# A change to a kernel

A Trainium2 kernel in Tile for eight cores. Each change is traced through the code before it is run; then its result is given, and at the end why.

## The inputs

From the reference program:

~~~python
kernel_name = 'mk_seq_preln_d2_jaxref_r8_026ea9'
~~~

The reference program's inputs, by name, type and shape, before any split over the cores:

~~~text
L0_attn_x: bfloat16 [2, 1024, 128]
L0_attn_W_Q: bfloat16 [16, 64, 128]
L0_attn_b_Q: bfloat16 [16, 64]
L0_attn_W_K: bfloat16 [16, 64, 128]
L0_attn_b_K: bfloat16 [16, 64]
L0_attn_W_V: bfloat16 [16, 64, 128]
L0_attn_b_V: bfloat16 [16, 64]
L0_attn_W_O: bfloat16 [16, 128, 64]
L0_attn_b_O: bfloat16 [128]
L0_ffn_wg_red: bfloat16 [16, 128]
L0_ffn_wg: bfloat16 [8, 16]
L0_ffn_w1: bfloat16 [8, 128, 512]
L0_ffn_b1: bfloat16 [8, 512]
L0_ffn_w2: bfloat16 [8, 512, 128]
L0_ffn_b2: bfloat16 [8, 128]
L1_attn_fc1_w: bfloat16 [128, 128]
L1_attn_fc1_b: bfloat16 [128]
L1_attn_in_proj_w: bfloat16 [512, 128]
L1_attn_conv_w: bfloat16 [256, 4]
L1_attn_conv_b: bfloat16 [256]
L1_attn_x_proj_w: bfloat16 [40, 256]
L1_attn_dt_proj_w: bfloat16 [256, 8]
L1_attn_dt_proj_b: bfloat16 [256]
L1_attn_A_log: bfloat16 [256, 16]
L1_attn_D: bfloat16 [256]
L1_attn_out_proj_w: bfloat16 [128, 256]
L1_attn_fc2_w: bfloat16 [128, 128]
L1_attn_fc2_b: bfloat16 [128]
L1_ffn_gate_w: bfloat16 [8, 128]
L1_ffn_gate_b: bfloat16 [8]
L1_ffn_rms_w: bfloat16 [8]
L1_ffn_w1: bfloat16 [8, 128, 256]
L1_ffn_b1: bfloat16 [8, 256]
L1_ffn_w2: bfloat16 [8, 256, 128]
L1_ffn_b2: bfloat16 [8, 128]
~~~

## The kernel

This version passes the check below. Parts that the changes do not touch are left out, as marked.

~~~python
import ml_dtypes
import numpy as np
import concourse.bass as bass
from concourse import mybir
BF = mybir.dt.bfloat16
F32 = mybir.dt.float32
I32 = mybir.dt.int32
AF = mybir.ActivationFunctionType
ALU = mybir.AluOpType
AX = mybir.AxisListType
ET = mybir.EngineType
G8 = [list(range(8))]
# ... lines 13 to 23 left out
def _consts():
    bf = ml_dtypes.bfloat16
    ident = np.eye(128, dtype=np.float32)
# ... lines 27 to 35 left out
    blk = np.zeros((4, 512), np.float32)
    for j in range(4):
        blk[j, j * 128 : j * 128 + 128] = 1.0
    return dict(
        ident=ident.astype(bf), identf=ident, sel=sel2.astype(bf), red=red.astype(bf),
        hmask=np.repeat(np.eye(4, dtype=np.float32), 32, 0).astype(bf),
        ineg=ineg.astype(bf), blk=blk.astype(bf),
    )
def kernel(tc, ins, outs):
    nc = tc.nc
    V, S, P, T, SP = nc.vector, nc.scalar, nc.gpsimd, nc.tensor, nc.sync
    I = {k.replace("L0_", "a_").replace("L1_", "b_"): v[(slice(None),) * len(v.shape)] for k, v in ins.items()}
    cst = {k: nc.inline_tensor(v, name="k_" + k) for k, v in _consts().items()}
    with (
        tc.sbuf_pool(name="w", bufs=1) as W,
        tc.sbuf_pool(name="wk", bufs=2) as K,
        tc.psum_pool(name="ps", bufs=2) as PS,
# ... lines 53 to 55 left out
    ):
        def big(name="big", dt=F32):
            return PS.tile([128, 1024], dt, tag="big", bufs=2, name=name)
        def acc(name="acc"):
            return PS.tile([128, 512], F32, tag="acc", bufs=1, name=name)
        def sm(name="sm", dt=F32):
            return PS.tile([128, 512 if dt == F32 else 1024], dt, tag="sm", bufs=3, name=name)
        def wt(shape, dt, name):
            return W.tile(shape, dt, name=name)
        ones = wt([128, 128], BF, "ones")
        V.memset(ones[:], 1.0)
        def warm(n, kind=None):
            wp = (kind or sm)("warm")
            for _ in range(n):
                T.matmul(wp[:, 0:512].rearrange("p (a b) -> p a b", a=4), lhsT=ones[:], rhs=ones[:].unsqueeze(1).to_broadcast([128, 4, 128]), start=True, stop=True)
        apid = S.partition_id()
        xb = wt([128, 2, 128], BF, "xb")
        for i in range(2):
            own = S.snap((apid % 4) * 256 + i * 128)
            S.dma_start(out=xb[:, i, :], in_=I["a_attn_x"][0, bass.ds(own, 128), :])
        xs_ = [wt([128, 2, 128], BF, f"xs{j}") for j in range(4)]
        def load_x(j):
            SP.dma_start(out=xs_[j][:], in_=I["a_attn_x"][0, j * 256 : j * 256 + 256, :].rearrange("(p i) d -> p i d", p=128))
# ... lines 79 to 81 left out
        SP.dma_start(out=wk[:], in_=I["a_attn_W_K"].rearrange("(a h) (k two) d -> (h k) a (two d)", a=4, two=2))
        SP.dma_start(out=wq[:], in_=I["a_attn_W_Q"].rearrange("(a h) (k two) d -> (h k) a (two d)", a=4, two=2))
        ident = wt([128, 128], BF, "ident")
        SP.dma_start(out=ident[:], in_=cst["ident"][:, :])
        load_x(1)
        S.preload_act_table_set("natural_log_exp_and_others")
        bq = wt([4, 128, 2], BF, "bq")
        P.dma_start(out=bq[:], in_=I["a_attn_b_Q"].rearrange("(a h) (k two) -> a (h k) two", a=4, two=2))
        wv = wt([128, 8, 128], BF, "wv")
        SP.dma_start(out=wv[:], in_=I["a_attn_W_V"].rearrange("h k d -> (h k) d").rearrange("(p a) d -> p a d", a=8))
# ... lines 92 to 97 left out
        SP.dma_start(out=identf[:], in_=cst["identf"][:, :])
        wo = wt([128, 16, 64], BF, "wo")
        SP.dma_start(out=wo[:], in_=I["a_attn_W_O"].rearrange("h d k -> d h k"))
        bv = wt([8, 128], BF, "bv")
        SP.dma_start(out=bv[:], in_=I["a_attn_b_V"].rearrange("(a h) k -> a (h k)", h=2))
        bo = wt([1, 128], BF, "bo")
        SP.dma_start(out=bo[:], in_=I["a_attn_b_O"].unsqueeze(0))
        wgr = wt([16, 128], BF, "wgr")
        SP.dma_start(out=wgr[:], in_=I["a_ffn_wg_red"][:, :])
        wg = wt([8, 16], BF, "wg")
        SP.dma_start(out=wg[:], in_=I["a_ffn_wg"][:, :])
        blk = wt([128, 512], BF, "blk")
        b1r = wt([128, 4, 128], BF, "b1r")
        c1r = wt([128, 2, 128], BF, "c1r")
        for t in (blk, b1r, c1r):
            V.memset(t[:], 0.0)
        b1v = I["a_ffn_b1"].rearrange("e h -> (e h)").rearrange("(a o j p) -> o j a p", a=4, o=2, j=4)
        c1v = I["b_ffn_b1"].rearrange("e h -> (e h)").rearrange("(a o j p) -> o j a p", a=2, o=2, j=4)
        for o in range(2):
            SP.dma_start(out=blk[64 * o : 64 * o + 4, :], in_=cst["blk"][:, :])
            SP.dma_start(out=b1r[64 * o : 64 * o + 4], in_=b1v[o])
        b2 = wt([8, 128], BF, "b2")
        SP.dma_start(out=b2[:], in_=I["a_ffn_b2"][:, :])
        w1 = [wt([128, 2, 512], BF, f"w1_{e}") for e in range(4)]
        w2 = [wt([128, 8, 128], BF, f"w2_{e}") for e in range(4)]
        for e in range(4):
            SP.dma_start(out=w1[e][:], in_=I["a_ffn_w1"][2 * e : 2 * e + 2].rearrange("e d h -> d e h"))
            SP.dma_start(out=w2[e][:], in_=I["a_ffn_w2"][2 * e : 2 * e + 2].rearrange("e (t p) d -> p (e t) d", p=128))
# ... lines 126 to 131 left out
        for j in range(4):
            o = SP.snap(((pid + j) % 4) * 64)
            rows = slice((j % 2) * 64, (j % 2) * 64 + 64)
            cols = slice(j * 64, j * 64 + 64)
            SP.dma_start(out=inpx[rows, j // 2, :], in_=I["b_attn_in_proj_w"][bass.ds(o, 64), :])
            SP.dma_start(out=cwb[:, cols, :], in_=I["b_attn_conv_w"][bass.ds(o, 64), :].unsqueeze(0).to_broadcast([128, 64, 4]))
            SP.dma_start(out=cw5[0:4, cols], in_=I["b_attn_conv_w"][bass.ds(o, 64), :].rearrange("c w -> w c"))
            SP.dma_start(out=convb[:, cols], in_=I["b_attn_conv_b"][bass.ds(o, 64)].unsqueeze(0))
            SP.dma_start(out=xpw[:, 64 + j * 64 : 128 + j * 64], in_=I["b_attn_x_proj_w"][:, bass.ds(o, 64)])
            if j == 3:
                SP.dma_start(out=xpw[:, 0:64], in_=I["b_attn_x_proj_w"][:, bass.ds(o, 64)])
        inpz = wt([64, 128], BF, "inpz")
        oz = SP.snap((pid % 4) * 64 + 256)
        SP.dma_start(out=inpz[:], in_=I["b_attn_in_proj_w"][bass.ds(oz, 64), :])
        fc1 = wt([128, 128], BF, "fc1")
        SP.dma_start(out=fc1[:], in_=I["b_attn_fc1_w"][:, :])
        fc1b = wt([128, 1], BF, "fc1b")
# ... lines 149 to 156 stand in the diff
            SP.dma_start(out=alog[64 * n : 64 * n + 64, :], in_=I["b_attn_A_log"][:, :])
            SP.dma_start(out=dD16[64 * n : 64 * n + 64, :], in_=I["b_attn_D"].unsqueeze(1))
        sel = wt([128, 8, 128], BF, "sel")
        SP.dma_start(out=sel[:], in_=cst["sel"][:, :].rearrange("p (k f) -> p k f", k=8))
        ineg = wt([5, 4], BF, "ineg")
        SP.dma_start(out=ineg[:], in_=cst["ineg"][:, :])
        red = wt([128, 8, 64], BF, "red")
        SP.dma_start(out=red[:], in_=cst["red"][:, :].rearrange("p (k f) -> p k f", k=8))
        outp = wt([128, 256], BF, "outp")
        SP.dma_start(out=outp[:], in_=I["b_attn_out_proj_w"][:, :])
        fc2 = wt([128, 128], BF, "fc2")
        SP.dma_start(out=fc2[:], in_=I["b_attn_fc2_w"][:, :])
        fc2b = wt([1, 128], BF, "fc2b")
        SP.dma_start(out=fc2b[:], in_=I["b_attn_fc2_b"].unsqueeze(0))
        gw = wt([8, 128], BF, "gw")
        SP.dma_start(out=gw[:], in_=I["b_ffn_gate_w"][:, :])
        gb = wt([1, 8], BF, "gb")
        SP.dma_start(out=gb[:], in_=I["b_ffn_gate_b"].unsqueeze(0))
        rw16 = wt([1, 8], BF, "rw16")
        SP.dma_start(out=rw16[:], in_=I["b_ffn_rms_w"].unsqueeze(0))
        for o in range(2):
            SP.dma_start(out=c1r[64 * o : 64 * o + 4], in_=c1v[o])
        c2 = wt([8, 128], BF, "c2")
        SP.dma_start(out=c2[:], in_=I["b_ffn_b2"][:, :])
        v1w = wt([128, 8, 256], BF, "v1w")
        SP.dma_start(out=v1w[:], in_=I["b_ffn_w1"].rearrange("e d h -> d e h"))
        v2w = wt([128, 16, 128], BF, "v2w")
        SP.dma_start(out=v2w[:], in_=I["b_ffn_w2"].rearrange("e (t p) d -> p (e t) d", p=128))
        eps = wt([128, 1], F32, "eps")
# ... lines 186 to 193 stand in the diff
        V.memset(f1b5[:], 0.0)
        e4 = wt([1, 5], BF, "e4")
        V.memset(e4[:], 0.0)
        V.memset(e4[:, 4:5], 1.0)
        yz = wt([64, 2, 1024], BF, "yz")
        P.memset(yz[:], 0.0)
        mhalf = wt([128, 2], F32, "mhalf")
        P.memset(mhalf[:], -0.5)
        vpid = V.partition_id()
        vb = V.snap(vpid // 4)
        tpid = T.partition_id()
        tb = T.snap(tpid // 4)
        eidx = wt([128, 8], F32, "eidx")
        for e in range(8):
            P.memset(eidx[:, e : e + 1], float(8 - e))
        def stats(src, n, name):
            st = K.tile([128, n, 6], F32, name=name + "st", tag=f"lnst{n}")
            mv = K.tile([128, n, 2], F32, name=name + "mv", tag=f"lnmv{n}", bufs=4)
# ... lines 212 to 216 left out
        def rstd_act(mv, n, name):
            rs = K.tile([128, n], F32, name=name + "rs", tag=f"lnrs{n}", bufs=4)
            S.activation(out=rs[:], in_=mv[:, :, 1], func=AF.Ln, bias=eps[:])
            S.activation(out=rs[:], in_=rs[:], func=AF.Exp, scale=-0.5)
            return rs
        def rstd(v, n, name, e=1e-5):
            rs = K.tile([128, n], F32, name=name + "rp", tag=f"lnrp{n}", bufs=4)
# ... lines 224 to 226 left out
        def run(*lists):
            lists = [list(x) for x in lists]
            while any(lists):
                for x in lists:
                    if x:
                        x.pop(0)()
# ... lines 233 to 238 left out
        def make_m():
            mps = [big("mp"), big("mp")]
            for a in range(4):
                for two in range(2):
                    for h in range(4):
# ... lines 244 to 246 left out
                        T.matmul(mps[h // 2][:, o : o + 128], lhsT=wq[r, a, c], rhs=wk[r, a, c], start=(two == 0), stop=(two == 1),
                                 tile_position=(32 * h, 0), skip_group_check=True)
            return mps
        def evac_m(mps, a0, a1):
            for g in range(2):
                S.copy(M[:].rearrange("p (a h) d -> p h a d", h=4)[:, 2 * g : 2 * g + 2, a0:a1],
# ... lines 253 to 255 left out
        class Ln1:
# ... lines 257 to 277 left out
            def tr(self, i=None):
                self.tp = sm("tp", BF)
                for k in range(2) if i is None else (i,):
                    T.transpose(self.tp[:, k * 128 : k * 128 + 128], self.xn[:, k, :], ident[:])
            def copy(self, eng, i=None):
                c = slice(0, 256) if i is None else slice(i * 128, i * 128 + 128)
                (S.copy if eng is S else V.tensor_copy)(self.dst[:, c], self.tp[:, c])
        Yall = wt([128, 32, 128], BF, "Yall")
        def make_y(i):
# ... lines 287 to 290 left out
            V.tensor_add(Yall[:, 4 * i : 4 * i + 4, :], yp[:].rearrange("p (h q) -> p h q", h=4), cb[:, 4 * hq : 4 * hq + 4].unsqueeze(2).to_broadcast([128, 4, 128]))
# ... lines 292 to 301 left out
        warm(5)
# ... lines 303 to 312 left out
        for two in range(2):
            T.transpose(bp[:, two * 4 : two * 4 + 4], bq[:, :, two], ident[0:4, 0:4])
# ... lines 315 to 318 left out
        V.tensor_tensor(out=bqb[:], in0=bqT[:].unsqueeze(3).to_broadcast([128, 2, 4, 4]), in1=hmask[:].unsqueeze(1).unsqueeze(1).to_broadcast([128, 2, 4, 4]), op=ALU.mult)
        xn1[0].copy(V)
        wp = acc("wvp")
        wp = wp[:].bitcast(BF)
        for a in range(8):
            T.transpose(wp[:, a * 128 : a * 128 + 128], wv[:, a, :], ident[:])
# ... lines 325 to 336 left out
        warm(3)
        S.copy(wvT[:].rearrange("d (p a) -> d a p", a=8), wp.rearrange("d (a p) -> d a p", a=8))
# ... lines 339 to 343 left out
        flg = wt([1, 1], I32, "flg")
        fs = wt([128, 32], F32, "fs")
        msq = []
        def flag_a():
            for a in range(2):
                m = K.tile([128, 8, 128], F32, name="msq", tag="dA", bufs=4)
                P.tensor_mul(m[:], M[:, 8 * a : 8 * a + 8, :], M[:, 8 * a : 8 * a + 8, :])
                msq.append(m)
        def flag_b(a):
            V.reduce_sum(fs[:, 4 * a : 4 * a + 4], msq[a // 2][:, 4 * (a % 2) : 4 * (a % 2) + 4, :], axis=AX.X)
        def flag_c():
            V.tensor_scalar_mul(fs[:, 0:16], fs[:, 0:16], 1.0 / M_LIM)
            V.scalar_tensor_tensor(out=fs[:, 16:32], in0=cb[:], scalar=1.0 / C_LIM, in1=cb[:], op0=ALU.mult, op1=ALU.mult)
        def flag_d():
            fp = sm("fp")
# ... lines 359 to 365 stand in the diff
        def prep_wo(i):
            wp = sm("wop", BF)
            for a in range(4):
                T.transpose(wp[:, a * 128 : a * 128 + 128], wo[:, 8 * i + 2 * a : 8 * i + 2 * a + 2, :].rearrange("p h k -> p (h k)"), ident[:])
            if i == 0:
                T.transpose(wp[:, 512:520], bv[:], ident[0:8, 0:8])
            V.tensor_copy(woT[:, 4 * i : 4 * i + 4].rearrange("p a d -> p (a d)"), wp[:, 0:512])
            if i == 0:
                V.tensor_copy(bvT[:], wp[:, 512:520])
        ccol = wt([128, 1], BF, "ccol")
        def prep_crow_a():
            cp = sm("cp")
            for a in range(8):
                T.matmul(cp[:, 0:1], lhsT=woT[:, a, :], rhs=bvT[:, a : a + 1], start=(a == 0), stop=(a == 7))
            V.tensor_copy(ccol[:], cp[:, 0:1])
        def prep_crow_b():
            cp = sm("cpr")
            T.matmul(cp[0:1, 0:128], lhsT=ccol[:], rhs=ident[:], start=True, stop=False)
            T.matmul(cp[0:1, 0:128], lhsT=ones[0:1, 0:1], rhs=bo[:], start=False, stop=True)
# ... lines 385 to 417 left out
        def prep_conv_a():
            V.tensor_copy(f1b5[:, 0:4], fc1b[:].to_broadcast([128, 4]))
            mp = sm("inpT", BF)
            for ct in range(2):
                T.transpose(mp[:, ct * 128 : ct * 128 + 128], inpx[:, ct, :], ident[:])
            T.transpose(mp[:, 256:320], inpz[:], ident[0:64, 0:64])
            V.tensor_copy(inpT[:], mp[:, 0:256])
            V.tensor_copy(zT[:], mp[:, 256:320])
        def prep_conv_b():
            mp = sm("WxTp")
            T.matmul(mp[:, 0:256], lhsT=fc1[:], rhs=inpT[:], start=True, stop=True)
            T.matmul(mp[:, 256:320], lhsT=fc1[:], rhs=zT[:], start=True, stop=True)
            for n in range(2):
                T.matmul(mp[64 * n : 64 * n + 64, 320:321], lhsT=zT[:], rhs=fc1b[:], start=True, stop=True)
            V.tensor_copy(Wx0[:], mp[:, 0:256])
            V.tensor_copy(WzT[:], mp[:, 256:320])
            V.tensor_copy(bz[:], mp[:, 320:321])
        def prep_conv_c():
            cv = cwb[:].rearrange("p c w -> p w c")
            V.tensor_mul(WxT[:, :, 64:320], Wx0[:].unsqueeze(1).to_broadcast([128, 4, 256]), cv)
            V.tensor_copy(WxT[:, :, 0:64], WxT[:, :, 256:320])
# ... lines 439 to 443 left out
        def prep_conv_d(mp):
            V.tensor_mul(biasL[:, 64:320], mp[0:5, 0:256], cw5[:])
            V.tensor_mul(biasL[:, 0:64], mp[0:5, 192:256], cw5[:, 192:256])
        def prep_conv_e():
            mp = sm("bTp")
            for n in range(2):
                for ct in range(2):
                    c0 = (64 if n == 0 else 0) + ct * 128
                    T.matmul(mp[:, 2 * n + ct : 2 * n + ct + 1], lhsT=biasL[0:5, c0 : c0 + 128], rhs=ineg[:, 3:4], start=True, stop=True)
            V.tensor_copy(biasT[:], mp[:, 0:4])
# ... lines 454 to 460 left out
        def prep_xp():
            mp = sm("xpT", BF)
            for v in range(4):
                T.transpose(mp[:, v * 40 : v * 40 + 40], xpw[:, vcol(v) : vcol(v) + 128], ident[0:40, 0:40])
            V.tensor_copy(xpTs[:].rearrange("p a b -> p (a b)"), mp[:, 0:160])
            mp = sm("dtwTp", BF)
            T.transpose(mp[0:8, 0:64], dtw[:], ident[0:64, 0:64])
            V.tensor_copy(dtwT[:], mp[0:8, 0:64])
        def prep_bc():
            for v in range(4):
                P.tensor_copy(Bl[:, v], xpTs[:, v, 8:24].unsqueeze(1).to_broadcast([128, 8, 16]))
                P.tensor_copy(Cl[:, v], xpTs[:, v, 24:40].unsqueeze(1).to_broadcast([128, 8, 16]))
# ... lines 473 to 480 left out
        def prep_A():
            S.activation(out=Aex[:], in_=alog[:], func=AF.Exp)
            dD = wt([128, 1], F32, "dD")
            P.tensor_copy(dD[:], dD16[:])
            for n in range(2):
                r = slice(64 * n, 64 * n + 64)
                P.tensor_scalar_mul(diagD[r, :], ident[r, 64 * n : 64 * n + 64], dD[r, :])
            P.tensor_scalar_mul(Aex[:], Aex[:], -1.0)
            P.tensor_mul(Asel[:].rearrange("p k (c n) -> p (k c) n", n=16), sel[:].rearrange("p k (c n) -> p (k c) n", n=16),
                         Aex[:].unsqueeze(1).to_broadcast([128, 64, 16]))
# ... lines 491 to 495 left out
        def prep_out_a():
            mp = sm("fc2T", BF)
            T.transpose(mp[:, 0:128], fc2[:], ident[:])
            T.transpose(mp[:, 128:136], gw[:], ident[0:8, 0:8])
# ... lines 500 to 502 left out
            T.matmul(mp[:, 0:8], lhsT=ones[0:1, :], rhs=rw16[:], start=True, stop=True)
            T.matmul(mp[0:1, 128:256], lhsT=ones[0:8, 0:1], rhs=c2[:], start=True, stop=True)
# ... lines 505 to 515 left out
        x2Tb = [wt([128, 128], BF, f"x2Tb{i}") for i in range(2)]
# ... lines 517 to 521 left out
        def norm_quad(i, op, width=4):
            rc = K.tile([128, 4, 1], F32, name="rc", tag="rc")
            ov = op[:, 0:260].rearrange("p (h k) -> p h k", h=4)
            V.reciprocal(rc[:], ov[:, :, 64:65])
            V.tensor_mul(Ob[i][:], ov[:, :, 0:64], rc[:].to_broadcast([128, 4, 64]))
        def ot_quad(i):
            qh, hq = i // 4, i % 4
            tp = sm("otp", BF)
            for a in range(2):
                T.transpose(tp[:, a * 128 : a * 128 + 128], Ob[i][:, 2 * a : 2 * a + 2, :].rearrange("p h k -> p (h k)"), ident[:])
            V.tensor_copy(OT[:, 2 * hq : 2 * hq + 2, qh * 128 : qh * 128 + 128], tp[:, 0:256].rearrange("p (a q) -> p a q", a=2))
        def chain_a0(qh, ap_=None):
            ap_ = ap_ or sm("ap_")
            for hp in range(6):
                T.matmul(ap_[:, 0:128], lhsT=OT[:, hp, qh * 128 : qh * 128 + 128], rhs=woT[:, hp, :], start=(hp == 0), stop=False, skip_group_check=True)
            return ap_
        def chain_a(qh, ap_=None):
            ap_ = ap_ or chain_a0(qh)
            T.matmul(ap_[:, 0:128], lhsT=ones[0:1, :], rhs=crow[:], start=False, stop=False, skip_group_check=True)
            for hp in range(6, 8):
                T.matmul(ap_[:, 0:128], lhsT=OT[:, hp, qh * 128 : qh * 128 + 128], rhs=woT[:, hp, :], start=False, stop=(hp == 7), skip_group_check=True)
            V.tensor_add(x1[:, qh, :], ap_[:, 0:128], xb[:, qh, :])
            return stats([x1[:, qh, :]], 1, f"l2{qh}")
        def chain_b(qh, mv, rs=None):
            rs = rs if rs is not None else rstd(mv[:, :, 1], 1, f"l2{qh}")
            xn2 = K.tile([128, 128], F32, name="xn2", tag="xn2")
            apply(xn2[:], x1[:, qh, :], mv, rs, 0)
            return xn2
        def chain_c(qh, xn2):
            tp = sm("x2T")
            T.transpose(tp[:, 0:128], xn2[:], identf[:])
            V.tensor_copy(x2Tb[qh][:], tp[:, 0:128])
            V.tensor_copy(x2Tf[qh][:], tp[:, 0:128])
        def chain_d(qh):
            gp = sm("glog")
            T.matmul(gp[:, 0:8], lhsT=x2Tf[qh][:], rhs=WgT[:], start=True, stop=True)
            lm = K.tile([128, 1], F32, name="lm", tag="lm")
            V.reduce_max(lm[:], gp[:, 0:8], axis=AX.X)
            V.tensor_scalar(out=gsub[qh][:], in0=gp[:, 0:8], scalar1=lm[:], scalar2=None, op0=ALU.subtract)
            eq = K.tile([128, 8], F32, name="eq", tag="eq")
            V.scalar_tensor_tensor(out=eq[:], in0=gp[:, 0:8], scalar=lm[:], in1=eidx[:], op0=ALU.is_equal, op1=ALU.mult)
            first = K.tile([128, 1], F32, name="first", tag="first")
            V.reduce_max(first[:], eq[:], axis=AX.X)
            V.tensor_scalar(out=gm[qh][:], in0=eq[:], scalar1=first[:], scalar2=None, op0=ALU.is_equal)
        def gate_exp(qh, fast):
            S.activation(out=gsub[qh][:], in_=gsub[qh][:], func=AF.Exp if fast else AF.Tanh, scale=1.0 if fast else 0.5)
        def chain_e(qh, fast):
            if fast:
                V.reduce_sum(score[qh][:], gsub[qh][:], axis=AX.X)
            else:
                V.tensor_scalar(out=gsub[qh][:], in0=gsub[qh][:], scalar1=-1.0, scalar2=1.0, op0=ALU.mult, op1=ALU.add)
                V.reciprocal(gsub[qh][:], gsub[qh][:])
                V.reduce_sum(score[qh][:], gsub[qh][:], axis=AX.X)
                V.tensor_scalar(out=score[qh][:], in0=score[qh][:], scalar1=2.0, scalar2=-8.0, op0=ALU.mult, op1=ALU.add)
            V.reciprocal(score[qh][:], score[qh][:])
            V.tensor_scalar_mul(gm[qh][:], gm[qh][:], score[qh][:])
        def chain_f(qh):
# ... lines 579 to 584 stand in the diff
            for i in range(2):
                T.matmul(sc[:, i * 512 : i * 512 + 512], lhsT=xnT[it % 4][:, i * 128 : i * 128 + 128],
                         rhs=Yall[:, it // 4 * 4 : it // 4 * 4 + 4, :].rearrange("p h q -> p (h q)"), start=True, stop=True)
            return sc
        def av(it):
            qd, sp = it // 4, it % 4
            if sp == 0:
                ops[qd] = acc("op")
            op = ops[qd]
            for i in range(2):
                for h in range(4):
                    T.matmul(op[:, h * 65 : h * 65 + 65], lhsT=Es[it][:, i, h * 128 : h * 128 + 128],
                             rhs=vaug[:, 2 * sp + i, 4 * (qd % 4) + h, :],
                             start=(sp == 0 and i == 0 and h == 0), stop=(sp == 3 and i == 1), skip_group_check=True)
            if sp == 3:
                norm_quad(qd, op)
        st_ = {}
        misc = {
            0: [lambda: warm(3), xn1[2].apply, xn1[3].apply, xn1[2].tr, lambda: xn1[2].copy(V), lambda: make_v(0)],
# ... lines 604 to 632 left out
        for it in range(32):
            E = K.tile([128, 2, 512], BF, name="E", tag="row", bufs=13)
            Es[it] = E
            S.activation(out=E[:].rearrange("p a b -> p (a b)"), in_=sc[:], func=AF.Exp, scale=0.125)
            if it + 1 < 32:
                sc = qk(it + 1)
            if it >= 2:
                av(it - 2)
            if 0 < it < 16:
                make_v(it)
            for f in misc.get(it, []):
                f()
        av(30)
        rv = nc.values_load(flg[0:1, 0:1], min_val=0, max_val=1,
                            skip_runtime_bounds_check_because="the flag is the result of a comparison, 0 or 1")
# ... lines 648 to 654 stand in the diff
                for h in range(2):
                    ss = big("ss")
                    for j in range(4):
                        T.matmul(ss[:, j * 256 : j * 256 + 256], lhsT=Yall[:, bass.ds(2 * i + h, 1), :].rearrange("p o q -> p (o q)"), rhs=xnT[j][:],
                                 start=True, stop=True)
                    nm = K.tile([128, 1], F32, name="nm", tag="nm")
                    V.reduce_max(nm[:], ss[:], axis=AX.X)
                    V.tensor_scalar_mul(nm[:], nm[:], -0.125)
                    Eq = K.tile([128, 1024], BF, name="Eq", tag="row", bufs=13)
                    S.activation(out=Eq[:], in_=ss[:], func=AF.Exp, scale=0.125, bias=nm[:])
                    tp = big("etp", BF)
                    for st in range(8):
                        T.transpose(tp[:, st * 128 : st * 128 + 128], Eq[:, st * 128 : st * 128 + 128], ident[:])
                    Et = K.tile([128, 8, 128], BF, name="Et", tag="row", bufs=13)
                    V.tensor_copy(Et[:].rearrange("p a b -> p (a b)"), tp[:])
                    for st in range(8):
                        T.matmul(op[:, h * 65 : h * 65 + 65], lhsT=Et[:, st, :], rhs=vaug[:, st, bass.ds((i % 8) * 2 + h, 1), :].rearrange("p o k -> p (o k)"),
                                 start=(h == 0 and st == 0), stop=(st == 7), skip_group_check=True)
                rc = K.tile([128, 2, 1], F32, name="src", tag="src")
                ov = op[:, 0:130].rearrange("p (h k) -> p h k", h=2)
                V.reciprocal(rc[:], ov[:, :, 64:65])
                so = K.tile([128, 2, 64], BF, name="so", tag="so")
                V.tensor_mul(so[:], ov[:, :, 0:64], rc[:].to_broadcast([128, 2, 64]))
                tp = sm("sotp", BF)
                T.transpose(tp[:, 0:128], so[:].rearrange("p h k -> p (h k)"), ident[:])
                V.tensor_copy(OT[:].rearrange("p a q -> p (a q)")[:, bass.ds((i % 8) * 256 + (i // 8) * 128, 128)], tp[:, 0:128])
            tp = sm("obp", BF)
            for a in range(2):
                T.transpose(tp[:, a * 128 : a * 128 + 128], OT[:, 6 + a, 128:256], ident[:])
            V.tensor_copy(Ob[7][:].rearrange("p h k -> p (h k)"), tp[:, 0:256])
            mv = chain_a(0)
            chain_c(0, chain_b(0, mv))
            chain_d(0)
# ... lines 688 to 716 stand in the diff
            for o in range(2):
                for t in range(4):
                    T.matmul(yp[:, o * 128 : o * 128 + 128], lhsT=hTs[s][:, o * 512 + t * 128 : o * 512 + t * 128 + 128],
                             rhs=w2[ep][:, o * 4 + t, :], start=(t == 0), stop=(t == 3))
            if ep == 2:
                T.matmul(yp[:, 256:384], lhsT=gmT[qh][:], rhs=b2[:], start=True, stop=True)
            def stt(o, first=None):
                V.scalar_tensor_tensor(out=accs[qh][o][:], in0=yp[:, o * 128 : o * 128 + 128], scalar=gm[qh][:, 2 * ep + o : 2 * ep + o + 1],
                                       in1=first if first is not None else accs[qh][o][:], op0=ALU.mult, op1=ALU.add)
            a0, a1 = accs[qh]
            if ep == 0:
                return [lambda: stt(0, x1[:, qh, :]), lambda: V.tensor_scalar_mul(a1[:], yp[:, 128:256], gm[qh][:, 1:2])]
            if ep == 3:
                return [lambda: stt(0),
                        lambda: V.scalar_tensor_tensor(out=x2[:, qh, :], in0=yp[:, 128:256], scalar=gm[qh][:, 7:8], in1=a0[:], op0=ALU.mult, op1=ALU.add)]
            if ep == 2:
                return [lambda: stt(0), lambda: stt(1), lambda: V.tensor_add(a1[:], a1[:], yp[:, 256:384]), lambda: V.tensor_add(a0[:], a0[:], a1[:])]
            return [lambda: stt(0), lambda: stt(1)]
        x3T = [wt([128, 128], BF, f"x3T{i}") for i in range(2)]
        ev = wt([128, 8, 256], BF, "ev")
        def ln3(qh, beside=()):
            mv = stats([x2[:, qh, :]], 1, f"l3{qh}")
            rs = rstd(mv[:, :, 1], 1, f"l3{qh}")
            for f in beside:
                f()
            xn3 = K.tile([128, 128], BF, name="xn3", tag="xn3")
            apply(xn3[:], x2[:, qh, :], mv, rs, 0)
            return xn3
        def ln3_t(qh, xn3):
# ... lines 746 to 799 stand in the diff
        u = wt([128, 2, 2, 512], BF, "u")
        zs = wt([128, 512], BF, "zs")
        def seq(t0, cnt):
            return xs[:, bass.ds(tb * 1024 + t0, cnt)]
        def conv(n, ct, o):
            c0 = vcol(2 * n + ct)
            for w in (3, 2, 1, 0):
                d = 3 - w if n == 0 else 0
                T.matmul(o[:, d:512], lhsT=WxT[:, w, c0 : c0 + 128], rhs=seq(n * 512 + w - 3 + d, 512 - d), start=(w == 3), stop=False, skip_group_check=True)
                if w == 3 and n == 0:
                    T.matmul(o[:, 0:3], lhsT=biasL[:, c0 : c0 + 128], rhs=ineg[:, 0:3], start=False, stop=False, skip_group_check=True)
            S.activation(out=u[:, n, ct, :], in_=o[:, 0:512], func=AF.Silu, bias=biasT[:, 2 * n + ct : 2 * n + ct + 1])
        conv(0, 0, sm("up00"))
        conv(0, 1, sm("up01"))
        zp = big("zp")
        for m in range(2):
            T.matmul(zp[0:64, m * 512 : m * 512 + 512], lhsT=WzT[:], rhs=seq(m * 512, 512), start=True, stop=True)
        for m in range(2):
            S.activation(out=zs[64 * m : 64 * m + 64, :], in_=zp[0:64, m * 512 : m * 512 + 512], func=AF.Silu, bias=bz[0:64, :])
# ... lines 819 to 821 left out
        conv(1, 1, big("up11"))
        S.preload_act_table_set("natural_log_exp_and_others")
        for ct in range(2):
            for n in range(2):
                T.matmul(dp[64 * n : 64 * n + 64, :], lhsT=WdT[:, 2 * n + ct, :], rhs=u[:, n, ct, :], start=False, stop=(ct == 1), skip_group_check=True)
        Bb = wt([128, 1024], BF, "Bb")
        Cb = wt([128, 1024], BF, "Cb")
        def bc(dst, lw):
            bp = big("bp")
# ... lines 831 to 840 left out
        S.activation(out=sp1[:], in_=dp[:], func=AF.Exp)
        S.activation(out=sp1[:], in_=sp1[:], func=AF.Ln, bias=1.0)
        S.copy(Cb[:], cbp[:])
        dt = wt([128, 512], BF, "dt")
        V.scalar_tensor_tensor(out=dt[:], in0=dp[:], scalar=88.0, in1=sp1[:], op0=ALU.max, op1=ALU.min)
        du = wt([128, 512], BF, "du")
        for n in range(2):
            r = slice(64 * n, 64 * n + 64)
            V.tensor_mul(du[r, :], dt[r, :], u[r, n, 0, :])
        def dta(k):
            ap2 = big("dA")
            for n in range(2):
                r = slice(64 * n, 64 * n + 64)
                T.matmul(ap2[:, n * 512 : n * 512 + 512], lhsT=Asel[r, k, :], rhs=dt[r, :], start=True, stop=True)
            dA = K.tile([128, 1024], F32, name="dA", tag="dA", bufs=4)
# ... lines 856 to 862 stand in the diff
                c = slice(n * 512, n * 512 + 512)
                T.matmul(dup[n][:] if k == 0 else dup[:, c], lhsT=sel[r, k, :], rhs=du[r, :], start=True, stop=True)
# ... lines 865 to 871 stand in the diff
        dA, dB, hS, hC = {}, {}, {}, {}
        def scan(k, halves=1):
            hS[k] = K.tile([128, 1024], BF, name="hs", tag="row", bufs=13)
            for n in range(halves):
                c = slice(n * 1024 // halves, (n + 1) * 1024 // halves)
                V.tensor_tensor_scan(out=hS[k][:, c], data0=dA[k][:, c], data1=dB[k][:, c], initial=0.0 if n == 0 else hS[k][:, 511:512],
                                     op0=ALU.mult, op1=ALU.add)
        def times_c(k, engs):
            hC[k] = K.tile([128, 1024], BF, name="hc", tag="row", bufs=13)
            for n, eng in enumerate(engs):
                c = slice(n * 1024 // len(engs), (n + 1) * 1024 // len(engs))
                eng.tensor_mul(hC[k][:, c], hS[k][:, c], Cb[:, c])
        def reduce_k(k, last=False):
            for n in range(2):
                T.matmul(ya[n][64 * n : 64 * n + 64, :], lhsT=red[:, k, :], rhs=hC[k][:, n * 512 : n * 512 + 512], start=False, stop=last,
                         skip_group_check=True)
# ... lines 888 to 892 left out
        ya = [acc("ya0"), sm("ya1")]
        for n in range(2):
            r = slice(64 * n, 64 * n + 64)
            T.matmul(ya[n][r, :], lhsT=diagD[r, :], rhs=u[r, n, 0, :], start=True, stop=False, skip_group_check=True)
# ... lines 897 to 916 left out
        warm(4, big)
# ... lines 918 to 925 left out
        warm(4, big)
# ... lines 927 to 937 left out
        with tc.collective(replica_groups=G8, shared_outs=[ey[:]], sems=1) as cc:
            (recv,) = cc.sems
            inc = cc.remote_dma_broadcast_einops(ey[:], yz[:].rearrange("p b (s f) -> p (b s) f", s=4), remote_sem=recv, rearrange="R p S f -> S p R f")
            cc.wait_inc(recv, inc, acquire=[ey[:]])
        S.preload_act_table_set("gelu_and_others")
        warm(8, big)
        x3 = wt([128, 2, 128], F32, "x3")
        x4T = [wt([128, 128], BF, f"x4T{i}") for i in range(2)]
        mvs, rss = [], []
        eyv = ey[:].rearrange("p o (i f) -> p o f i", i=2)
        for i in range(2):
            mp = sm("mo")
            T.matmul(mp[:, 0:128], lhsT=ones[0:1, :], rhs=fc2b[:], start=True, stop=False)
# ... lines 951 to 956 left out
        def ffn_bias(a, hps):
            for o in range(2):
                T.matmul(hps[o], lhsT=c1r[64 * o : 64 * o + 64, a, :], rhs=blk[64 * o : 64 * o + 64, :], start=True, stop=True, tile_position=(64 * o, 0))
            return hps
        def ffn_mm1(i, a, hps):
            for o in range(2):
                for j in range(4):
                    k = a * 8 + o * 4 + j
                    T.matmul(hps[o][:, j * 128 : j * 128 + 128], lhsT=v1w[:, k // 2, (k % 2) * 128 : (k % 2) * 128 + 128], rhs=x4T[i][:], start=False, stop=True,
                             skip_group_check=True)
        def ffn_gelu(hp):
            hT = K.tile([128, 1024], BF, name="hT1", tag="row", bufs=13)
            if isinstance(hp, list):
                for o in range(2):
                    S.activation(out=hT[:, o * 512 : o * 512 + 512], in_=hp[o][:], func=AF.Gelu)
            else:
                S.activation(out=hT[:], in_=hp[:], func=AF.Gelu)
# ... lines 974 to 989 stand in the diff
            T.matmul(o, lhsT=ones[0:1, :], rhs=gb[:], start=False, stop=True)
        ln4(0)
        ffn_mm1(0, 0, banks(hp00))
        h0 = [ffn_gelu(hp00)]
# ... lines 994 to 1001 stand in the diff
        ffn_mm1(1, 0, banks(hp10))
        l1 = wt([128, 2, 8], F32, "l1")
        V.tensor_copy(l1[:].rearrange("p a e -> p (a e)"), gp[:, 0:16])
        sq = wt([128, 2, 8], F32, "sq")
        V.tensor_mul(sq[:], l1[:], l1[:])
        ms = wt([128, 2], F32, "ms")
        V.reduce_sum(ms[:], sq[:], axis=AX.X)
        rm = rstd(ms[:], 2, "rms", e=8.0 * float(np.finfo(np.float32).eps))
        V.tensor_mul(l1[:], l1[:], rwb[:].to_broadcast([128, 2, 8]))
        lm1 = wt([128, 2], F32, "lm1")
        V.reduce_max(lm1[:], l1[:], axis=AX.X)
        V.tensor_sub(l1[:], l1[:], lm1[:].unsqueeze(2).to_broadcast([128, 2, 8]))
        V.tensor_mul(l1[:], l1[:], rm[:].unsqueeze(2).to_broadcast([128, 2, 8]))
        th1 = wt([128, 2, 8], F32, "th1")
        ng = wt([128, 2], F32, "ng")
        def gate1():
            S.activation(out=th1[:], in_=l1[:], func=AF.Tanh, scale=float(np.sqrt(8.0)))
# ... lines 1019 to 1025 left out
        def ffn_out(yp, hT, a):
            if a == 0:
                T.matmul(yp[:, 0:128], lhsT=ones[0:1, :], rhs=c2s[:], start=True, stop=False)
            for k in range(8 * a, 8 * a + 8):
                T.matmul(yp[:, 0:128], lhsT=hT[:, (k % 8) * 128 : (k % 8) * 128 + 128], rhs=v2w[:, k, :], start=False, stop=(k == 15))
        def fin(i, yp):
            V.scalar_tensor_tensor(out=xo[i][:], in0=yp[:, 0:128], scalar=ng[:, i : i + 1], in1=x3[:, i, :], op0=ALU.mult, op1=ALU.add)
        h1 = [ffn_gelu(hp10)]
        gate1()
        hp11 = big("hp11")
        ffn_bias(1, banks(hp11))
        ffn_mm1(1, 1, banks(hp11))
# ... lines 1038 to 1046 left out
        with tc.collective(replica_groups=G8, shared_outs=[eo[0][:], eo[1][:]], sems=2) as cc:
            for i in range(2):
                inc = cc.remote_dma_broadcast_einops(eo[i][:], xo[i][:], remote_sem=cc.sems[i], repeat="R p f -> S p R f")
            for i in range(2):
                cc.wait_inc(cc.sems[i], inc, acquire=[eo[i][:]])
        for i, eng in enumerate((SP, S)):
            eng.dma_start(out=outs[0][:, :, :].flatten().rearrange("(r j p d) -> j p r d", r=8, j=2, p=128)[i], in_=eo[i][:])
~~~

## The check

Each version is built for the chip and then run in the instruction-level simulator with its race detector on. The run must end, and the outputs must be finite and agree with the reference within bounds. A version can fail by a data race, a semaphore race, a deadlock, NaN or inf, wrong values, a read of memory that it has not written, or a refusal by the build. The simulator fills memory that was never written with NaN and refuses most reads of bytes that still belong to an earlier tile. Tile gives a tile its slot at its first write; tiles of one tag take their slots in the order in which the code first writes them, while other ready work may be reordered; a deadlock over slots is found when the kernel is built.

## Change 1, to the kernel above

~~~diff
--- before.py
+++ after.py
@@ -149,8 +149,9 @@
         SP.dma_start(out=fc1b[:], in_=I["b_attn_fc1_b"].unsqueeze(1))
         dtw = wt([64, 8], BF, "dtw")
         SP.dma_start(out=dtw[:], in_=I["b_attn_dt_proj_w"][:, :])
-        dtbr = wt([1, 64], BF, "dtbr")
-        SP.dma_start(out=dtbr[:], in_=I["b_attn_dt_proj_b"].unsqueeze(0))
+        dtbr = wt([128, 64], BF, "dtbr")
+        V.memset(dtbr[:], 0.0)
+        SP.dma_start(out=dtbr[0:1, :], in_=I["b_attn_dt_proj_b"].unsqueeze(0))
         alog = wt([128, 16], BF, "alog")
         dD16 = wt([128, 1], BF, "dD16")
         for n in range(2):
@@ -186,8 +187,6 @@
         V.memset(eps[:], 1e-5)
         vaug = wt([128, 8, 16, 65], BF, "vaug")
         V.memset(vaug[:, :, :, 64:65], 1.0)
-        ones5 = wt([1, 512], BF, "ones5")
-        V.memset(ones5[:], 1.0)
         onesf = wt([128, 1], F32, "onesf")
         V.memset(onesf[:], 1.0)
         f1b5 = wt([128, 5], BF, "f1b5")
@@ -359,7 +358,7 @@
             T.matmul(fp[0:1, 0:32], lhsT=onesf[:], rhs=fs[:], start=True, stop=True)
             fm = wt([1, 1], F32, "fm")
             V.reduce_max(fm[:], fp[0:1, 0:32], axis=AX.X)
-            V.tensor_scalar(out=flg[:], in0=fm[:], scalar1=1.0, scalar2=None, op0=ALU.is_lt)
+            V.tensor_scalar(out=flg[:], in0=fm[:], scalar1=1.0, scalar2=None, op0=ALU.is_gt)
         woT = wt([128, 8, 128], BF, "woT")
         crow = wt([1, 128], BF, "crow")
         bvT = wt([128, 8], BF, "bvT")
@@ -579,6 +578,28 @@
             gp = sm("gmT")
             T.transpose(gp[0:8, 0:128], gm[qh][:], identf[:])
             V.tensor_copy(gmT[qh][:], gp[0:8, 0:128])
+        hTs = {}
+        accs = [[wt([128, 128], F32, f"moe{i}{o}") for o in range(2)] for i in range(2)]
+        def moe_bias(s, hps=None):
+            ep = s % 4
+            hps = hps or big("hps")
+            for o in range(2):
+                T.matmul(hps[:, o * 512 : o * 512 + 512], lhsT=b1r[64 * o : 64 * o + 64, ep, :], rhs=blk[64 * o : 64 * o + 64, :], start=True, stop=True,
+                         tile_position=(64 * o, 0), skip_group_check=True)
+            return hps
+        def moe_mm1(s, hps=None):
+            qh, ep = s // 4, s % 4
+            hps = moe_bias(s, hps)
+            for o in range(2):
+                for t in range(4):
+                    c = o * 512 + t * 128
+                    T.matmul(hps[:, c : c + 128], lhsT=w1[ep][:, o, t * 128 : t * 128 + 128], rhs=x2Tb[qh][:], start=False, stop=True,
+                             skip_group_check=True)
+            return hps
+        def moe_gelu(s, hps):
+            hT = K.tile([128, 1024], BF, name="hT", tag="row", bufs=13)
+            S.activation(out=hT[:], in_=hps[:], func=AF.Gelu)
+            hTs[s] = hT
         ops = {}
         def qk(it):
             sc = big("sc")
@@ -648,7 +669,7 @@
         warm(2)
         av(31)
         ap_ = chain_a0(1)
-        warm(2)
+        hps = [moe_mm1(0), moe_mm1(1)]
         def slow_attention():
             with tc.For_i(0, 16) as i:
                 op = acc("sop")
@@ -688,29 +709,10 @@
             gate_exp(0, True)
             chain_e(0, True)
             chain_a0(1, ap_)
+            for s in range(2):
+                moe_mm1(s, hps[s])
         with tc.If(rv > 0, preferred_fallthrough_block=False):
             slow_attention()
-        S.preload_act_table_set("gelu_and_others")
-        hTs = {}
-        accs = [[wt([128, 128], F32, f"moe{i}{o}") for o in range(2)] for i in range(2)]
-        def moe_bias(s):
-            ep = s % 4
-            hps = big("hps")
-            for o in range(2):
-                T.matmul(hps[:, o * 512 : o * 512 + 512], lhsT=b1r[64 * o : 64 * o + 64, ep, :], rhs=blk[64 * o : 64 * o + 64, :], start=True, stop=True,
-                         tile_position=(64 * o, 0))
-            return hps
-        def moe_mm1(s, hps=None):
-            qh, ep = s // 4, s % 4
-            hps = hps or moe_bias(s)
-            for o in range(2):
-                for t in range(4):
-                    c = o * 512 + t * 128
-                    T.matmul(hps[:, c : c + 128], lhsT=w1[ep][:, o, t * 128 : t * 128 + 128], rhs=x2Tb[qh][:], start=False, stop=True,
-                             skip_group_check=True)
-            hT = K.tile([128, 1024], BF, name="hT", tag="row", bufs=13)
-            S.activation(out=hT[:], in_=hps[:], func=AF.Gelu)
-            hTs[s] = hT
         def moe_mm2(s):
             qh, ep = s // 4, s % 4
             yp = sm("yp0")
@@ -746,54 +748,56 @@
             tp = sm("x3T", BF)
             T.transpose(tp[:, 0:128], xn3[:], ident[:])
             V.tensor_copy(x3T[qh][:], tp[:, 0:128])
-        hp = moe_bias(0)
+        S.preload_act_table_set("gelu_and_others")
+        def step1(s):
+            moe_gelu(s, moe_mm1(s))
+        for s in range(2):
+            moe_gelu(s, hps[s])
         ot_quad(7)
         mv = chain_a(1, ap_)
-        moe_mm1(0, hp)
-        moe_mm1(1)
+        run(moe_mm2(0))
+        step1(2)
         xn2 = chain_b(1, mv)
-        run(moe_mm2(0))
-        moe_mm1(2)
+        run(moe_mm2(1))
         chain_f(0)
         chain_c(1, xn2)
-        run(moe_mm2(1))
+        step1(3)
         chain_d(1)
         gate_exp(1, False)
-        moe_mm1(3)
+        run(moe_mm2(2))
         chain_e(1, False)
-        run(moe_mm2(2))
-        moe_mm1(4)
+        step1(4)
         run(moe_mm2(3))
         chain_f(1)
-        moe_mm1(5)
+        step1(5)
+        prep_conv_a()
         run(moe_mm2(4))
         xn3 = ln3(0)
-        moe_mm1(6)
+        step1(6)
+        prep_conv_b()
         run(moe_mm2(5))
         ln3_t(0, xn3)
-        moe_mm1(7)
+        prep_conv_c()
+        step1(7)
         S.preload_act_table_set("silu_and_others")
         with tc.collective(replica_groups=G8, shared_outs=[ev[:]], sems=2) as cc:
             for qh in range(2):
                 if qh == 1:
                     run(moe_mm2(6))
-                    prep_conv_a()
                     run(moe_mm2(7))
-                    xn3 = ln3(1, [prep_conv_b])
                     bL = prep_conv_d0()
+                    xn3 = ln3(1, [lambda: prep_conv_d(bL)])
                     prep_xp()
-                    warm(3, big)
+                    warm(2, big)
                     ln3_t(1, xn3)
                 inc = cc.remote_dma_broadcast_einops(ev[:, :, qh * 128 : qh * 128 + 128], x3T[qh][:], remote_sem=cc.sems[qh], repeat="R p f -> S p R f")
             for qh in range(2):
                 cc.wait_inc(cc.sems[qh], inc, acquire=[ev[:]])
         dp = acc("dp")
         for n in range(2):
-            T.matmul(dp[64 * n : 64 * n + 64, :], lhsT=dtbr[:], rhs=ones5[:], start=True, stop=False, skip_group_check=True)
-        prep_conv_d(bL)
-        prep_conv_c()
+            T.matmul(dp[64 * n : 64 * n + 64, :].rearrange("p (a b) -> p a b", a=4), lhsT=dtbr[:], rhs=ones[:].unsqueeze(1).to_broadcast([128, 4, 128]), start=True, stop=False, skip_group_check=True)
+        prep_conv_e()
         prep_dt()
-        prep_conv_e()
         prep_bc()
         warm(3, big)
         xs = ev[:].rearrange("p r f -> p (r f)")
@@ -856,7 +860,7 @@
             S.activation(out=dA[:], in_=ap2[:], func=AF.Exp)
             return dA
         def dbu(k):
-            dBu = K.tile([128, 1024], BF, name="dBu", tag="row", bufs=13)
+            dBu = K.tile([128, 1024], BF, name="dBu", tag="dBu", bufs=4)
             dup = [sm("dup0"), sm("dup0")] if k == 0 else big("dup")
             for n in range(2):
                 r = slice(64 * n, 64 * n + 64)
@@ -865,7 +869,7 @@
                 if k == 0:
                     V.tensor_mul(dBu[:, c], dup[n][:], Bb[:, c])
             if k > 0:
-                dus = K.tile([128, 1024], BF, name="dus", tag="row", bufs=13)
+                dus = K.tile([128, 1024], BF, name="dus", tag="dus", bufs=2)
                 S.copy(dus[:], dup[:])
                 P.tensor_mul(dBu[:], dus[:], Bb[:])
             return dBu
@@ -974,16 +978,15 @@
             return hT
         def banks(hp):
             return [hp[o][:] for o in range(2)] if isinstance(hp, list) else [hp[:, o * 512 : o * 512 + 512] for o in range(2)]
-        hp00, hp01 = big("hp00"), big("hp01")
-        for a, hp in ((0, hp00), (1, hp01)):
+        hp00, hp01, hp10 = big("hp00"), big("hp01"), [acc("hp10"), sm("hp10")]
+        for a, hp in ((0, hp00), (1, hp01), (0, hp10)):
             ffn_bias(a, banks(hp))
-        warm(2)
         xn4 = wt([128, 2, 128], BF, "xn4")
+        x4p = sm("x4T", BF)
         def ln4(i):
             apply(xn4[:, i, :], x3[:, i, :], mvs[i], rss[i], 0)
-            tp = sm("x4T", BF)
-            T.transpose(tp[:, 0:128], xn4[:, i, :], ident[:])
-            V.tensor_copy(x4T[i][:], tp[:, 0:128])
+            T.transpose(x4p[:, i * 128 : i * 128 + 128], xn4[:, i, :], ident[:])
+            V.tensor_copy(x4T[i][:], x4p[:, i * 128 : i * 128 + 128])
         def gate(i):
             o = gp[:, i * 8 : i * 8 + 8]
             T.matmul(o, lhsT=x4T[i][:], rhs=gwT[:], start=True, stop=False)
@@ -994,8 +997,6 @@
         ln4(1)
         ffn_mm1(0, 1, banks(hp01))
         h0.append(ffn_gelu(hp01))
-        hp10 = [acc("hp10"), sm("hp10")]
-        ffn_bias(0, banks(hp10))
         gp = sm("g1")
         gate(0)
         gate(1)
~~~

### Trace

1. Hunks in order.
 - `dtbr` grows from [1,64] to [128,64], with a memset and a one-row DMA.
 - `ones5` is removed.
 - The flag compare goes from `is_lt` to `is_gt`.
 - `hTs`, `accs`, `moe_bias` and `moe_mm1` move above the attention loop. `moe_mm1` no longer does the Gelu; `moe_gelu` does (tag "row").
 - `warm(2)` before the branch becomes `hps = [moe_mm1(0), moe_mm1(1)]` (tag "big", PSUM).
 - `slow_attention` gains `moe_mm1(s, hps[s])` at its end.
 - The MoE steps after the branch are reordered, with `prep_conv_a/b/c` moved in.
 - The `dp` seed becomes a K=128 matmul on `ones`.
 - `dBu` and `dus` get tags of their own (4 and 2 slots).
 - `hp10` and its bias move up, and both `ln4` calls share one `x4p` (tag "sm").

2. `dtbr`: is any row unwritten at the K=128 matmul? `V.memset(dtbr[:], 0.0)` covers all 128 rows, then the DMA overwrites row 0. Both touch one tile, so Tile orders them. `ones` is [128,128] of 1.0, and its broadcast view gives 4×128 = 512 columns. The product is row 0 times 1 plus 127 zero rows, the same bias as before. Each output fills 64 partitions of one 2 KiB bank. Correct.

3. `ones5`: its only printed use was the old `dp` seed, now gone. Left-out lines could name it, but no printed one does.

4. Flag: `fm` is the largest of the column sums, which are scaled by 1/M_LIM and 1/C_LIM. With `is_gt`, the branch `rv > 0` runs the slow path when a bound is exceeded. Before, it ran when the bounds held. The slow path subtracts the row maximum, so either direction can give right values; what matters now is that the fast path's chain for block 0 has filled `x2Tb[0]` and `gm[0]`. Those calls lie in the left-out `misc` lines. The slow block is traced and scheduled whatever the runtime flag is.

5. PSUM budget. "big" is `[128, 1024]` F32, 4 KiB per partition, two banks, `bufs=2`: four banks. "acc" has one bank and "sm" three. 4 + 1 + 3 = 8, all the banks a partition has, so no further "big" slot exists.

6. The "big" slots up to the branch. In trip it=0, `sc` of `qk(0)` is read by the Exp and `qk(1)` takes the other slot. In trip 15 the pair alternates the same way. In trip 31 the last `sc` is read by the Exp and `if it + 1 < 32` makes no new one. After that Exp both slots come free. `moe_mm1(0)` calls `moe_bias(0, None)`, and `hps = hps or big("hps")` takes one slot at the first bias matmul. `moe_mm1(1)` takes the other. "big" is now 2 of 2 occupied.

7. When do those two tiles end? Their later accessors are `moe_mm1(s, hps[s])` at the end of `slow_attention`, which writes the same tiles, and `for s in range(2): moe_gelu(s, hps[s])`, which stands after `with tc.If(rv > 0, ...)`. A tile's release depends on all of its accessors, so neither slot is freed until its Gelu after the branch.

8. Does the slow block need a "big" slot in between? In its loop, `ss = big("ss")` is written by `T.matmul(ss[:, j * 256 : ...])`, then `tp = big("etp", BF)` by the transposes. Both carry tag "big": `def big` fixes `tag="big"`, and a BF [128,1024] tile still takes a slot sized to the largest tile of the tag. So the first write of `ss` at h=0 needs a slot while `hps[0]` and `hps[1]` hold both.

9. Could a reorder free one? The Gelu of `hps[0]` must follow the rewrite by `moe_mm1(0, hps[0])` inside the block. The If body is scheduled as one discrete unit, so the Gelu cannot come between. The rewrite in turn needs `x2Tb[0]` from `chain_c(0, ...)`, which depends on `OT`, hence on the loop's `Et`, hence on `ss`. Thus `ss` waits for a slot, the slot for the Gelu, the Gelu for the block, and the block for `ss`. Could `ss` come before `hps` instead? Tiles of one tag are first written in code order, and `hps` comes first. The cycle stands on every schedule and whatever the flag's value.

10. Did the earlier kernel have this hold? There `hp = moe_bias(0)` stood after the If. Only `ap_` ("sm") was held across the block, leaving two "sm" slots for the single `sotp`, `obp` and chain tiles. "big" was empty at the If, so `ss` and `etp` had both slots. The hold on "big" is new.

11. MoE order after the branch. `moe_mm2(2)` reads `gmT[0]`, and `chain_f(0)` precedes it. `step1(4)` reads `x2Tb[1]`, and `chain_c(1, xn2)` precedes it. `moe_mm2(4)` follows `chain_e(1, False)`, and `moe_mm2(6)` follows `chain_f(1)`. `hTs[s]` is set by `moe_gelu` before each `moe_mm2(s)`. Data names hold.

12. Conv preparation. `prep_conv_b` follows a, and c reads `Wx0` from b. `prep_conv_d(bL)` writes `biasL`, and `prep_conv_e` reads it later. `prep_conv_d0` is left out, so its operands cannot be checked here.

13. Tail. `hp10` takes "acc" and one "sm", `x4p` another "sm" and `gp` the third, which fits once the `mo` tiles end. The halves of `x4p` are disjoint columns of bf16 transposes; these overwrite and never accumulate, so the bits that a second transpose clears do no harm. The Trainium skill's PSUM page says `first_mm` clears bits and not data, so the first half stays readable.

14. SBUF: new tags add 4×2 KiB + 2×2 KiB = 12 KiB per partition, and `ones5` gives back 1 KiB. The total cannot be formed with lines left out.

15. Ranking: the slot cycle of step 9 is certain and met while the kernel is being built, ahead of any run. Space in step 14 is only possible. The forecast is a deadlock over the two "big" slots, held by `hps` across the If while `ss` asks for one.

Verdict before the run: it deadlocks (chance of passing: 6 in 100).

### Result

The version deadlocked.

~~~text
concourse.bass_interp.DeadlockException: Deadlock detected!
Tile ss_1250 (needed by I-1237, BassTileLoopBlock from kernel.py::674) is waiting for a slot of tag 'big' of pool 'ps' (bufs=2); all of that tag's slots are held by hps_1214, hps_1225.
If the tiles on a line above must be live at the same time, raise bufs= for their tag or give some of them another tag.
Core 0 deadlocked waiting for tile slot ss_1250 (space=PSUM, bytes=524288, tag=Some("big_ps_101")) in instruction I-1237
Core 0, ins I-1316, InstMatmult from kernel.py::704 deadlocked waiting for instruction I-1314, InstTensorCopy from kernel.py::701 to complete in instruction I-1316
Core 0, ins I-1316, InstMatmult from kernel.py::704 deadlocked waiting for instruction I-1313, InstMatmult from kernel.py::700 to start in instruction I-1316
Core 0, ins I-1316, InstMatmult from kernel.py::704 deadlocked waiting for instruction I-1237, BassTileLoopBlock from kernel.py::674 to start in instruction I-1316
Core 0, ins I-1317, InstMatmult from kernel.py::704 deadlocked waiting for instruction I-1314, InstTensorCopy from kernel.py::701 to complete in instruction I-1317
Core 0, ins I-1317, InstMatmult from kernel.py::704 deadlocked waiting for instruction I-1316, InstMatmult from kernel.py::704 to start in instruction I-1317
Core 0, ins I-1317, InstMatmult from kernel.py::704 deadlocked waiting for instruction I-1313, InstMatmult from kernel.py::700 to start in instruction I-1317
Core 0, ins I-1318, InstTensorCopy from kernel.py::705 deadlocked waiting for instruction I-1317, InstMatmult from kernel.py::704 to complete in instruction I-1318
Core 0, ins I-1318, InstTensorCopy from kernel.py::705 deadlocked waiting for instruction I-1316, InstMatmult from kernel.py::704 to complete in instruction I-1318
Core 0, ins I-1318, InstTensorCopy from kernel.py::705 deadlocked waiting for instruction I-1313, InstMatmult from kernel.py::700 to start in instruction I-1318
Core 0, ins I-1318, Inst
~~~

## Trying a fix

Steps 8 and 9 found this: `ss_1250`, needed by loop I-1237, lacks a "big" slot because `hps_1214` and `hps_1225` hold both. The slow block rewrites both `hps` tiles anyway, so its scores and transposes can use them as scratch; PSUM has no ninth bank.

~~~diff
--- before.py
+++ after.py
@@ -675,5 +675,5 @@
                 op = acc("sop")
                 for h in range(2):
-                    ss = big("ss")
+                    ss = hps[0]
                     for j in range(4):
                         T.matmul(ss[:, j * 256 : j * 256 + 256], lhsT=Yall[:, bass.ds(2 * i + h, 1), :].rearrange("p o q -> p (o q)"), rhs=xnT[j][:],
@@ -684,9 +684,9 @@
                     Eq = K.tile([128, 1024], BF, name="Eq", tag="row", bufs=13)
                     S.activation(out=Eq[:], in_=ss[:], func=AF.Exp, scale=0.125, bias=nm[:])
-                    tp = big("etp", BF)
+                    tp = hps[1][:].bitcast(BF)
                     for st in range(8):
                         T.transpose(tp[:, st * 128 : st * 128 + 128], Eq[:, st * 128 : st * 128 + 128], ident[:])
                     Et = K.tile([128, 8, 128], BF, name="Et", tag="row", bufs=13)
-                    V.tensor_copy(Et[:].rearrange("p a b -> p (a b)"), tp[:])
+                    V.tensor_copy(Et[:].rearrange("p a b -> p (a b)"), tp[:, 0:1024])
                     for st in range(8):
                         T.matmul(op[:, h * 65 : h * 65 + 65], lhsT=Et[:, st, :], rhs=vaug[:, st, bass.ds((i % 8) * 2 + h, 1), :].rearrange("p o k -> p (o k)"),
~~~

The slow block then asks for no "big" slot. Its scores fill `hps[0]`, its 1024 bf16 columns fill the first bank of `hps[1]`, and `moe_mm1(s, hps[s])` rebuilds both with `start=True` biases before the Gelus. On the fast path neither tile is touched. Tile orders the reuse between heads and trips. Risks left are SBUF space for the 12 KiB of new tags, the now reversed flag, and left-out users of `ones5` or `dtbr`. Chance of passing: 80 in 100.

The patched version passed the check.

The run confirms that the build finds slots for every tile and that the check's outputs agree; the patched version was not run on a chip. It does not show which arm of the flag ran, so the slow block's reuse is not proven by itself. The patch cures the fault and keeps the early `moe_mm1` calls.

## Why change 1 failed

A slot is released only after all accessors of its tile, and an If body is ordered as one unit whatever the flag's value. So tiles that are written before the branch, rewritten in its body and read after it keep their slots throughout, and the body can use only what `bufs=2` leaves. The code's `bufs=2` sets the count, and the build's message names the two holders, `hps_1214` and `hps_1225`, and the tile that waits, `ss_1250`. Before the change, no "big" tile was live across the branch.

On a chip. The build stops while the instructions are being ordered, so no program exists and nothing reaches a chip.

The trace in hindsight. Steps 5 to 9 decided it, and they hold. Step 10 holds too: the earlier kernel's `moe_bias(0)` stood after the If. The limit on SBUF left open in step 14 did not stop the patched version, which keeps the new `dBu` and `dus` tags. Step 12 rested on left-out lines of `prep_conv_d0`; the patched version keeps that order and passes. The removal of `ones5` in step 3 stands as well.

To carry over. When a change writes tiles before a branch and uses them after it, take their slots off the tag's `bufs`. What is left must hold at least the tiles of that tag that are first written inside the branch and live there at one time.
